# A change to a kernel

A Trainium2 kernel in Tile for eight cores. Each change is traced through the code before it is run; then its result is given, and at the end why.

## The inputs

From the reference program:

~~~python
kernel_name = 'mk_adaln_ffn_d1_seqx_r4_062ded'
~~~

The reference program's inputs, by name, type and shape, before any split over the cores:

~~~text
x: bfloat16 [64, 64, 256]
cond_8: bfloat16 [64, 8]
L0_cond_W_base: bfloat16 [256, 256]
L0_cond_b_base: bfloat16 [256]
L0_cond_As: bfloat16 [8, 16, 256]
L0_cond_Bs: bfloat16 [8, 256, 16]
L0_ffn_gate_w: bfloat16 [8, 256]
L0_ffn_w_gate: bfloat16 [8, 256, 352]
L0_ffn_w_up: bfloat16 [8, 256, 352]
L0_ffn_w_down: bfloat16 [8, 352, 256]
L0_ffn_sw_gate: bfloat16 [256, 704]
L0_ffn_sw_up: bfloat16 [256, 704]
L0_ffn_sw_down: bfloat16 [704, 256]
~~~

## The kernel

This version passes the check below.

~~~python
import concourse.bass as bass
import concourse.tile as tile
from concourse import mybir
from concourse.libnrt import (
    PhysicalAddress,
    get_dma_mask_from_physical,
    logical_to_physical_core_id,
)
BF = mybir.dt.bfloat16
F32 = mybir.dt.float32
ACT = mybir.ActivationFunctionType
OP = mybir.AluOpType
AX = mybir.AxisListType
ET = mybir.EngineType
C = 56
CP = 100
CO = CP - C
EULER = 2.718281828459045
NC8 = [list(range(8))]
ORDER = [0, 4, 1, 5, 2, 6, 3, 7]
def input_shard_spec():
    ax = ("core_a", "core_b", "hbm")
    return {"x": (ax, None, None), "cond_8": (ax, None)}
def kernel(tc, ins, outs):
    nc = tc.nc
    out = outs[0].rearrange("b s d -> (b s) d")
    x = ins["x"].rearrange("b s d -> (b s) d")
    with (
        tc.sbuf_pool(name="const", bufs=1) as cp,
        tc.sbuf_pool(name="work", bufs=3) as wp,
        tc.psum_pool(name="ps", bufs=1) as pp,
        tc.manual_schedule(engines={ET.PE, ET.Activation, ET.DVE, ET.Pool}),
    ):
        ident = cp.tile([128, 128], BF, name="ident")
        nc.gpsimd.memset(ident[:], 1.0)
        nc.gpsimd.affine_select(out=ident[:], in_=ident[:], compare_op=OP.is_equal, fill=0.0, base=0, pattern=[[1, 128]], channel_multiplier=-1)
        xs = cp.tile([128, 4, 256], BF, name="xs")
        nc.sync.dma_start(out=xs[:, 0:2], in_=x[0:256].rearrange("(t p) d -> p t d", p=128))
        nc.scalar.dma_start(out=xs[:, 2:4], in_=x[256:512].rearrange("(t p) d -> p t d", p=128))
        wb = cp.tile([128, 2, 256], BF, name="wb")
        nc.scalar.dma_start(out=wb[:], in_=ins["L0_cond_W_base"].rearrange("(k p) c -> p k c", p=128))
        As = cp.tile([128, 256], BF, name="As")
        nc.sync.dma_start(out=As[:], in_=ins["L0_cond_As"].rearrange("e r c -> (e r) c"))
        Bs = cp.tile([128, 2, 8, 16], BF, name="Bs")
        for k in range(2):
            nc.sync.dma_start(out=Bs[:, k], in_=ins["L0_cond_Bs"][:, k * 128:(k + 1) * 128, :].rearrange("e o r -> o e r"))
        cw = cp.tile([8, 8], BF, name="cw")
        nc.gpsimd.dma_start(out=cw[:], in_=ins["cond_8"][:, :])
        gw = cp.tile([8, 256], BF, name="gw")
        nc.gpsimd.dma_start(out=gw[:], in_=ins["L0_ffn_gate_w"][:, :])
        bb = cp.tile([128, 2], BF, name="bb")
        nc.gpsimd.dma_start(out=bb[:], in_=ins["L0_cond_b_base"].rearrange("(k p) -> p k", p=128))
        swg = cp.tile([128, 2, 704], BF, name="swg")
        nc.sync.dma_start(out=swg[:], in_=ins["L0_ffn_sw_gate"].rearrange("(k p) f -> p k f", p=128))
        swu = cp.tile([128, 2, 704], BF, name="swu")
        nc.sync.dma_start(out=swu[:], in_=ins["L0_ffn_sw_up"].rearrange("(k p) f -> p k f", p=128))
        wg = cp.tile([128, 8, 2, 384], BF, name="wg")
        wu = cp.tile([128, 8, 2, 384], BF, name="wu")
        wd = cp.tile([128, 8, 3, 256], BF, name="wd")
        swd = cp.tile([128, 6, 256], BF, name="swd")
        for e in ORDER:
            nc.sync.dma_start(out=wg[:, e, :, 0:352], in_=ins["L0_ffn_w_gate"][e].rearrange("(k p) f -> p k f", p=128))
            nc.sync.dma_start(out=wu[:, e, :, 0:352], in_=ins["L0_ffn_w_up"][e].rearrange("(k p) f -> p k f", p=128))
            nc.sync.dma_start(out=wd[:, e, 0:2], in_=ins["L0_ffn_w_down"][e, 0:256].rearrange("(k p) d -> p k d", p=128))
            nc.sync.dma_start(out=wd[0:96, e, 2], in_=ins["L0_ffn_w_down"][e, 256:352])
        nc.sync.dma_start(out=swd[:, 0:5], in_=ins["L0_ffn_sw_down"][0:640, :].rearrange("(k p) d -> p k d", p=128))
        nc.sync.dma_start(out=swd[64:128, 5], in_=ins["L0_ffn_sw_down"][640:704, :])
        warm = cp.tile([128, 512], BF, name="warm")
        nc.vector.memset(warm[:], 0.0)
        lut = cp.tile([128, 1], F32, name="lut")
        nc.scalar.activation(lut[:], warm[:, 0:1], ACT.Silu)
        two8 = cp.tile([8, 8], BF, name="two8")
        nc.gpsimd.tensor_scalar(out=two8[:], in0=ident[0:8, 0:8], scalar1=2.0, scalar2=None, op0=OP.mult)
        one = cp.tile([128, 1], BF, name="one")
        nc.gpsimd.memset(one[:], 1.0)
        io8 = cp.tile([128, 8], mybir.dt.uint32, name="io8")
        nc.gpsimd.iota(io8[:], pattern=[[1, 8]], base=0, channel_multiplier=0, allow_small_or_imprecise_dtypes=True)
        ut = cp.tile([128, 128], BF, name="ut")
        nc.gpsimd.memset(ut[:], 1.0)
        nc.gpsimd.affine_select(out=ut[:], in_=ut[:], compare_op=OP.is_gt, fill=0.0, base=0, pattern=[[1, 128]], channel_multiplier=-1)
        iof = cp.tile([128, C], F32, name="iof")
        nc.gpsimd.iota(iof[:], pattern=[[1, C]], base=1, channel_multiplier=0, allow_small_or_imprecise_dtypes=True)
        ioc = [cp.tile([128, C], BF, name=f"ioc{i}") for i in range(2)]
        nc.gpsimd.tensor_copy(ioc[0][:], iof[:])
        nc.gpsimd.tensor_scalar(out=ioc[1][:], in0=iof[:], scalar1=-1.0, scalar2=C + 1.0, op0=OP.mult, op1=OP.add)
        cwx = cp.tile([8, 8, 16], BF, name="cwx")
        nc.gpsimd.tensor_copy(cwx[:], cw[:].unsqueeze(2).to_broadcast([8, 8, 16]))
        sid = cp.tile([128, 2], F32, name="sid")
        nc.gpsimd.iota(sid[:, 0:1], pattern=[[0, 1]], base=1, channel_multiplier=1, allow_small_or_imprecise_dtypes=True)
        nc.gpsimd.tensor_scalar(out=sid[64:128, 0:1], in0=sid[64:128, 0:1], scalar1=-64.0, scalar2=None, op0=OP.add)
        nc.gpsimd.tensor_scalar(out=sid[:, 1:2], in0=sid[:, 0:1], scalar1=-1.0, scalar2=C + 1.0, op0=OP.mult, op1=OP.add)
        ee = cp.tile([128, 32], F32, name="ee")
        nc.gpsimd.memset(ee[:], EULER)
        bbf = cp.tile([128, 2], F32, name="bbf")
        nc.gpsimd.tensor_copy(bbf[:], bb[:])
        ggb = [cp.tile([128, 3, 2, 64], BF, name=f"ggb{i}") for i in range(4)]
        for i in range(4):
            nc.vector.memset(ggb[i][:], 0.0)
        gs = [cp.tile([128, 512], BF, name=f"gs{j}") for j in range(6)]
        nc.vector.memset(gs[5][0:64], 0.0)
        nc.vector.memset(swd[0:64, 5], 0.0)
        for w in (wg, wu):
            nc.gpsimd.memset(w[:, :, :, 352:384], 0.0)
        swt = cp.tile([128, 2, 2, 64], BF, name="swt")
        nc.gpsimd.tensor_copy(swt[:, :, 0], swg[:, :, 640:704])
        nc.gpsimd.tensor_copy(swt[:, :, 1], swu[:, :, 640:704])
        res = cp.tile([128, 4, 256], F32, name="res")
        xg = [cp.tile([128, 2, 8, CP], BF, name=f"xg{g}") for g in range(2)]
        nc.gpsimd.memset(xg[0][:, :, :, C:CP], 0.0)
        pK = pp.tile([128, 512], F32, name="pK", tag="po", bufs=2)
        for _ in range(5):
            nc.tensor.matmul(pK[:], warm[:, 0:128], warm[:], start=True, stop=True)
        xT = cp.tile([128, 2, 512], BF, name="xT")
        def x_transpose(c):
            pX = pp.tile([128, 512], BF, name="pX", tag="pg", bufs=2)
            for t in range(4):
                nc.tensor.transpose(pX[:, t * 128:(t + 1) * 128], xs[:, t, c * 128:(c + 1) * 128], ident[:])
            nc.vector.tensor_copy(xT[:, c], pX[:])
        WT = [cp.tile([128, 2, 128], BF, name=f"WT{m}") for m in range(2)]
        def w_transpose(m):
            pW = pp.tile([128, 2, 128], BF, name="pW", tag="pW")
            for c in range(2):
                nc.tensor.transpose(pW[:, c], wb[:, m, c * 128:(c + 1) * 128], ident[:])
            nc.scalar.copy(WT[m][:], pW[:])
        x_transpose(0)
        pA = pp.tile([128, 2, 128], BF, name="pA", tag="pA")
        for c in range(2):
            nc.tensor.transpose(pA[:, c], As[:, c * 128:(c + 1) * 128], ident[:])
        AT = cp.tile([128, 2, 128], BF, name="AT")
        nc.scalar.copy(AT[:], pA[:])
        x_transpose(1)
        w_transpose(0)
        pS = pp.tile([128, 8], F32, name="pS", tag="pu", bufs=2)
        wx = cp.tile([128, 8], F32, name="wx")
        nc.tensor.matmul(pS[:], cwx[:].rearrange("p e r -> p (e r)"), two8[:], start=True, stop=True)
        nc.vector.tensor_copy(wx[:], pS[:])
        pH = pp.tile([128, 512], F32, name="pH", tag="pg", bufs=2)
        for c in range(2):
            nc.tensor.matmul(pH[:], AT[:, c], xT[:, c], start=(c == 0), stop=(c == 1))
        w_transpose(1)
        pB = pp.tile([128, 2, 128], BF, name="pB", tag="pu", bufs=2)
        for c in range(2):
            nc.tensor.transpose(pB[:, c], Bs[:, c].rearrange("p e r -> p (e r)"), ident[:])
        BT = cp.tile([128, 2, 128], BF, name="BT")
        nc.scalar.copy(BT[:], pB[:])
        hr = [slice(0, 256), slice(256, 512)]
        hs = [cp.tile([128, 256], BF, name=f"hs{h}") for h in range(2)]
        for h in range(2):
            nc.vector.tensor_tensor(
                out=hs[h][:].rearrange("p (b s) -> p b s", b=4),
                in0=pH[:, hr[h]].rearrange("p (b s) -> p b s", b=4),
                in1=wx[:, 4 * h:4 * h + 4].unsqueeze(2).to_broadcast([128, 4, 64]),
                op=OP.mult,
            )
        xp = cp.tile([128, 2, 512], BF, name="xp")
        pY = [[pp.tile([128, 256], F32, name=f"pY{m}{h}", tag=("po", "pu")[m], bufs=2) for h in range(2)] for m in range(2)]
        pG = pp.tile([128, 2, 8], BF, name="pG", tag="pA")
        for c in range(2):
            nc.tensor.transpose(pG[:, c], gw[:, c * 128:(c + 1) * 128], ident[0:8, 0:8])
        gT = cp.tile([128, 2, 8], BF, name="gT")
        for h in range(2):
            for m in range(2):
                for c in range(2):
                    nc.tensor.matmul(pY[m][h][:], WT[m][:, c], xT[:, c, hr[h]], start=(c == 0), stop=False)
            for m in range(2):
                nc.tensor.matmul(pY[m][h][:], BT[:, m], hs[h][:], start=False, stop=True)
                if m:
                    nc.vector.tensor_scalar(out=xp[:, m, hr[h]], in0=pY[m][h][:], scalar1=bbf[:, m:m + 1], scalar2=None, op0=OP.add)
                else:
                    nc.scalar.activation(xp[:, m, hr[h]], pY[m][h][:], ACT.Identity, bias=bbf[:, m:m + 1])
            if h == 0:
                nc.scalar.copy(gT[:], pG[:])
        lg = cp.tile([128, 4, 8], F32, name="lg")
        mx = cp.tile([128, 4, 8], F32, name="mx")
        mask = cp.tile([128, 32], BF, name="mask")
        qc = cp.tile([128, 2, 2, 2, 8], BF, name="qc")
        q, comb = qc[:, :, 0], qc[:, :, 1]
        ex = cp.tile([128, 4, 8], F32, name="ex")
        em = cp.tile([128, 4, 8], F32, name="em")
        pL = pp.tile([128, 4, 8], F32, name="pL", tag="pA")
        def logits(ts):
            for t in ts:
                for c in range(2):
                    nc.tensor.matmul(pL[:, t], xp[:, c, t * 128:(t + 1) * 128], gT[:, c], start=(c == 0), stop=(c == 1))
        def top2():
            ix = cp.tile([128, 4, 8], mybir.dt.uint32, name="ix")
            for t in range(4):
                nc.vector.max(mx[:, t], pL[:, t])
            for t in range(4):
                nc.vector.max_index(ix[:, t], mx[:, t], pL[:, t])
            mk2 = cp.tile([128, 2, 4, 8], BF, name="mk2")
            for j in range(2):
                nc.vector.tensor_tensor(
                    out=mk2[:, j], in0=io8[:].unsqueeze(1).to_broadcast([128, 4, 8]),
                    in1=ix[:, :, j:j + 1].to_broadcast([128, 4, 8]), op=OP.is_equal)
            nc.vector.tensor_tensor(out=mask[:], in0=mk2[:, 0].rearrange("p t e -> p (t e)"), in1=mk2[:, 1].rearrange("p t e -> p (t e)"), op=OP.add)
        def slots():
            pP = pp.tile([128, 32], F32, name="pP", tag="pA")
            nc.tensor.matmul(pP[:], ut[:], mask[:], start=True, stop=True)
            nc.vector.scalar_tensor_tensor(out=q.rearrange("p g t e -> p g (t e)"), in0=pP[:].rearrange("p (g x) -> p g x", g=2), scalar=1.0, in1=mask[:].rearrange("p (g x) -> p g x", g=2), op0=OP.add, op1=OP.mult)
        def weights_exp():
            ls = cp.tile([128, 4, 8], F32, name="ls")
            nc.gpsimd.tensor_tensor(out=ls[:], in0=lg[:], in1=mx[:, :, 0:1].to_broadcast([128, 4, 8]), op=OP.subtract)
            nc.gpsimd.tensor_tensor(out=ex[:].rearrange("p t e -> p (t e)"), in0=ee[:], in1=ls[:].rearrange("p t e -> p (t e)"), op=OP.pow)
            nc.gpsimd.tensor_tensor(out=em[:].rearrange("p t e -> p (t e)"), in0=ex[:].rearrange("p t e -> p (t e)"), in1=mask[:], op=OP.mult)
            nc.gpsimd.memset(xg[1][:, :, :, C:CP], 0.0)
            nc.gpsimd.tensor_copy(res[:], xs[:])
        def weights():
            Z = cp.tile([128, 4], F32, name="Z")
            nc.vector.tensor_reduce(out=Z[:], in_=ex[:], axis=AX.X, op=OP.add)
            den = cp.tile([128, 4], F32, name="den")
            nc.vector.tensor_reduce(out=den[:], in_=em[:], axis=AX.X, op=OP.add)
            nc.vector.scalar_tensor_tensor(out=den[:], in0=Z[:], scalar=1e-20, in1=den[:], op0=OP.mult, op1=OP.add)
            nc.vector.reciprocal(den[:], den[:])
            nc.vector.scalar_tensor_tensor(out=comb, in0=em[:].rearrange("p (g t) e -> p g t e", g=2), scalar=2.5, in1=den[:].rearrange("p (g t) -> p g t", g=2).unsqueeze(3).to_broadcast([128, 2, 2, 8]), op0=OP.mult, op1=OP.mult)
        xk = [cp.tile([128, 2, 256], BF, name=f"xk{i}") for i in range(2)]
        def tokmajor():
            pT = pp.tile([128, 4, 256], BF, name="pT", tag="pW")
            for t in range(4):
                for c in range(2):
                    nc.tensor.transpose(pT[:, t, c * 128:(c + 1) * 128], xp[:, c, t * 128:(t + 1) * 128], ident[:])
            for i in range(2):
                nc.scalar.copy(xk[i][:], pT[:, 2 * i:2 * i + 2])
        def shared_glu(j, between=None):
            if j == 5:
                pg = pp.tile([128, 512], F32, name="pg", tag="pW")
                for c in range(2):
                    nc.tensor.matmul(pg[:], swt[:, c].rearrange("p a f -> p (a f)"), xp[:, c], start=(c == 0), stop=(c == 1))
                sg = wp.tile([128, 512], BF, name="sg", tag="sg")
                nc.scalar.activation(sg[64:128], pg[0:64], ACT.Silu)
                return lambda: nc.vector.tensor_tensor(out=gs[5][64:128], in0=pg[64:128], in1=sg[64:128], op=OP.mult)
            w = slice(j * 128, (j + 1) * 128)
            pg = pp.tile([128, 512], F32, name="pg", tag="pg", bufs=2)
            pu = pp.tile([128, 512], F32, name="pu", tag="pu", bufs=2)
            rs = [slice(0, 512)] if j else [slice(0, 256), slice(256, 512)]
            for i, r in enumerate(rs):
                for c in range(2):
                    nc.tensor.matmul(pg[:, r], swg[:, c, w], xp[:, c, r], start=(c == 0), stop=(c == 1))
                if between:
                    between()
                for c in range(2):
                    nc.tensor.matmul(pu[:, r], swu[:, c, w], xp[:, c, r], start=(c == 0), stop=(c == 1))
                if j == 0 and i == 0:
                    logits(range(4))
            if j == 0:
                top2()
            sg = wp.tile([128, 512], BF, name="sg", tag="sg")
            nc.scalar.activation(sg[:], pg[:], ACT.Silu)
            if j == 0:
                nc.scalar.copy(lg[:], pL[:])
            return lambda: nc.vector.tensor_tensor(out=gs[j][:], in0=pu[:], in1=sg[:], op=OP.mult)
        S = [cp.tile([128, 8, C], BF, name=f"S{t}") for t in range(4)]
        def select(t):
            nc.vector.tensor_tensor(out=S[t][:], in0=ioc[t % 2][:].unsqueeze(1).to_broadcast([128, 8, C]),
                                    in1=q[:, t // 2, t % 2].unsqueeze(2).to_broadcast([128, 8, C]), op=OP.is_equal)
        def gather(t):
            ps = []
            for c in range(2):
                tag = ("pA" if c else "pW") if t else "po"
                pX2 = pp.tile([128, 8, C], F32, name="pX2", tag=tag, bufs=2 if tag == "po" else 1)
                nc.tensor.matmul(pX2[:].rearrange("p e c -> p (e c)"), xk[t // 2][:, t % 2, c * 128:(c + 1) * 128], S[t][:].rearrange("p e c -> p (e c)"), start=True, stop=True)
                ps.append(pX2)
            def place():
                for c in range(2):
                    if t % 2:
                        dst = xg[t // 2][:, c, :, CO:CP]
                        nc.vector.tensor_tensor(out=dst, in0=ps[c][:], in1=dst, op=OP.add)
                    else:
                        nc.scalar.copy(xg[t // 2][:, c, :, 0:C], ps[c][:])
            return place
        Y = [cp.tile([128, 4, 256], BF, name=f"Y{t}") for t in range(4)]
        ST = [cp.tile([128, 4, 128], BF, name=f"ST{t}") for t in range(4)]
        live = {}
        def pair(p):
            a = p[:, :, 0:C]
            return bass.AP(a.tensor, a.offset, [a.ap[0], a.ap[1], (CO, 2), (1, C)])
        def glu(g, n):
            e = ORDER[n]
            pg = pp.tile([128, 3, CP], F32, name="pg", tag="pg", bufs=2)
            pu = pp.tile([128, 3, CP], F32, name="pu", tag="pu", bufs=2)
            for w, p in ((wg, pg), (wu, pu)):
                for j in range(3):
                    for c in range(2):
                        nc.tensor.matmul(p[:, j], w[:, e, c, j * 128:(j + 1) * 128], xg[g][:, c, e], start=(c == 0), stop=(c == 1))
            sg = wp.tile([128, 3, CP], BF, name="sgr", tag="sgr")
            nc.scalar.activation(sg[:], pg[:], ACT.Silu)
            gg = ggb[n % 4]
            nc.vector.tensor_tensor(out=gg[:, :, :, 0:C], in0=pair(pu), in1=pair(sg), op=OP.mult)
            live[g, n] = gg
        def down(g, n):
            e = ORDER[n]
            gg = live.pop((g, n))
            po = pp.tile([128, 256], F32, name="poy", tag="po", bufs=2)
            for j in range(3):
                m = 128 if j < 2 else 96
                nc.tensor.matmul(po[:], gg[:m, j].rearrange("p t c -> p (t c)"), wd[:m, e, j], start=(j == 0), stop=(j == 2))
            r = slice(e // 4 * 64, e // 4 * 64 + 64)
            for tt in range(2):
                nc.scalar.copy(Y[2 * g + tt][r, e % 4], po[tt * 64:(tt + 1) * 64])
        qcT = cp.tile([64, 128], BF, name="qcT")
        qd = tc.dram_tile([64, 128], BF, name="qd")
        qb = [cp.tile([128, 2, 2, 512], BF, name=f"qb{g}") for g in range(2)]
        def spread():
            pQ = pp.tile([64, 128], BF, name="pQ", tag="pA")
            nc.tensor.transpose(pQ[:], qc[:].rearrange("p g a t e -> p (g a t e)"), ident[:])
            nc.scalar.copy(qcT[:], pQ[:])
            nc.sync.dma_start(out=qd[:, :], in_=qcT[:])
            for g in range(2):
                for h in range(2):
                    src = qd[:, :].rearrange("(g a t h i) k -> g h (a t) (i k)", a=2, g=2, t=2, h=2)[g, h]
                    nc.sync.dma_start(out=qb[g][h * 64:(h + 1) * 64].rearrange("p a t x -> p (a t) x"), in_=src.unsqueeze(0).to_broadcast([64, 4, 512]))
        def scatter(t):
            b = qb[t // 2]
            nc.vector.scalar_tensor_tensor(out=ST[t][:].rearrange("p i k -> p (i k)"), in0=b[:, 0, t % 2], scalar=sid[:, t % 2:t % 2 + 1], in1=b[:, 1, t % 2], op0=OP.is_equal, op1=OP.mult)
        over = cp.tile([1, 1], mybir.dt.int32, name="over")
        def count():
            pN = pp.tile([1, 48], F32, name="pN", tag="pA")
            nc.tensor.matmul(pN[:, 0:32], one[:], mask[:], start=True, stop=True)
            for i in range(2):
                nc.tensor.matmul(pN[:, 32:48], one[:], mask[:].rearrange("p (g i e) -> p i g e", i=2, e=8)[:, i], start=(i == 0), stop=(i == 1))
            top = cp.tile([1, 2], F32, name="top")
            nc.vector.tensor_reduce(out=top[:, 0:1], in_=pN[:, 0:32], axis=AX.X, op=OP.max)
            nc.vector.tensor_reduce(out=top[:, 1:2], in_=pN[:, 32:48], axis=AX.X, op=OP.max)
            nc.vector.scalar_tensor_tensor(out=over[:], in0=top[:, 0:1], scalar=float(CO), in1=top[:, 1:2], op0=OP.add, op1=OP.max)
        def overflow():
            nc.vector.memset(sid[:], -1.0)
            co = cp.tile([128, 4, 8], F32, name="co")
            nc.vector.tensor_copy(co[:].rearrange("p (g t) e -> p g t e", g=2), comb)
            go = cp.tile([128, 3, 512], BF, name="go")
            with tc.For_i(0, 8) as e:
                for j in range(3):
                    pg = pp.tile([128, 512], F32, name="pgo", tag="pg", bufs=2)
                    pu = pp.tile([128, 512], F32, name="puo", tag="pu", bufs=2)
                    for w, p in ((wg, pg), (wu, pu)):
                        for c in range(2):
                            nc.tensor.matmul(p[:], w[:, bass.ds(e, 1), c, j * 128:(j + 1) * 128], xp[:, c], start=(c == 0), stop=(c == 1))
                    sg = wp.tile([128, 512], BF, name="sgo", tag="sg")
                    nc.scalar.activation(sg[:], pg[:], ACT.Silu)
                    nc.vector.tensor_tensor(out=go[:, j], in0=pu[:], in1=sg[:], op=OP.mult)
                for t in range(4):
                    po = pp.tile([128, 256], F32, name="poo", tag="pg", bufs=2)
                    for j in range(3):
                        m = 128 if j < 2 else 96
                        nc.tensor.matmul(po[:], go[:m, j, t * 128:(t + 1) * 128], wd[:m, bass.ds(e, 1), j], start=(j == 0), stop=(j == 2))
                    nc.vector.scalar_tensor_tensor(out=res[:, t], in0=po[:], scalar=co[:, t, bass.ds(e, 1)], in1=res[:, t], op0=OP.mult, op1=OP.add)
        pC = {}
        fin = [cp.tile([128, 256], BF, name=f"fin{t}") for t in range(4)]
        recv = [cp.tile([128, 8, 256], BF, name=f"recv{t}") for t in range(4)]
        def bank(t):
            pC[t] = pp.tile([128, 256], F32, name="pC", tag="pA" if t % 2 else "pW")
        def shared_mm(p, t, stop, js=range(6)):
            for j in js:
                nc.tensor.matmul(p[:], gs[j][:, t * 128:(t + 1) * 128], swd[:, j], start=(j == 0), stop=(stop and j == 5))
        def shared_first(t):
            pD = pp.tile([128, 256], F32, name="pD", tag="po", bufs=2)
            shared_mm(pD, t, True)
            return lambda: nc.vector.tensor_tensor(out=res[:, t], in0=pD[:], in1=res[:, t], op=OP.add)
        def shared_into(t, js=range(6)):
            if t not in pC:
                bank(t)
            shared_mm(pC[t], t, False, js)
        def combine(t):
            first = t not in pC
            if first:
                bank(t)
            for i in range(4):
                nc.tensor.matmul(pC[t][:], ST[t][:, i], Y[t][:, i], start=(first and i == 0), stop=(i == 3))
            nc.vector.tensor_tensor(out=fin[t][:], in0=pC[t][:], in1=res[:, t], op=OP.add)
        parts = [(0, slice(0, 8)), (1, slice(0, 8)), (2, slice(0, 2)), (2, slice(2, 4)), (3, slice(0, 2)), (2, slice(4, 8)), (3, slice(2, 4)), (3, slice(4, 8))]
        def exchange(cc, tiles):
            ids = [i for i, (t, _) in enumerate(parts) if t in tiles]
            for arm in tc.SwitchCoreId([ET.Pool], n=512):
                rank = arm.logical % 8
                base = arm.logical - rank
                def engines(r):
                    src, dst = (logical_to_physical_core_id((base + k) % 128, arm.node_id_4 & 1, trn_type="TRN2") for k in (r, 0))
                    return get_dma_mask_from_physical(src, dst)
                pa = PhysicalAddress.from_phys(logical_to_physical_core_id(base % 128, arm.node_id_4 & 1, trn_type="TRN2"))
                mask = engines(rank)
                for t in tiles:
                    (i,) = [i for i in ids if parts[i][0] == t and rank in range(8)[parts[i][1]]]
                    cc.remote_dma(recv[t][:, rank], fin[t][:], remote_sem=cc.sems[i], local_sem=cc.sems[8],
                                  pid=pa.pnc, routing_id=pa.rid, dma_engine_mask=mask)
                if rank == 0:
                    for i in ids:
                        t, r = parts[i]
                        cc.wait_inc(cc.sems[i], sum(engines(k).bit_count() for k in range(8)[r]), acquire=[recv[t][:, r]])
                if 3 in tiles:
                    cc.wait_inc(cc.sems[8], 4 * mask.bit_count(), acquire_for_writing=[f[:] for f in fin], block_collective=True)
            for arm in tc.SwitchCoreId([ET.SP], n=512):
                if arm.logical % 8 == 0:
                    for i in ids:
                        t, r = parts[i]
                        nc.sync.dma_start(out=out.rearrange("(r t p) d -> t p r d", r=8, p=128)[t][:, r], in_=recv[t][:, r])
        with tc.collective(replica_groups=NC8, shared_outs=[r[:] for r in recv], sems=9) as cc:
            shared_glu(0)()
            weights_exp()
            times1 = shared_glu(1)
            slots()
            tokmajor()
            select(0)
            times1()
            times2 = shared_glu(2)
            gather(0)()
            select(1)
            times2()
            places = []
            times3 = shared_glu(3, lambda: places.append(gather(1)))
            places[0]()
            times3()
            shared_glu(4)()
            times5 = shared_glu(5)
            glu(0, 0)
            glu(0, 1)
            weights()
            count()
            glu(0, 2)
            times5()
            down(0, 0)
            glu(0, 3)
            down(0, 1)
            spread()
            select(2)
            worst = nc.values_load(over[0:1, 0:1], min_val=0, max_val=256)
            glu(0, 4)
            down(0, 2)
            gather(2)()
            select(3)
            glu(0, 5)
            down(0, 3)
            gather(3)()
            add0 = shared_first(0)
            add1 = shared_first(1)
            with tc.If(worst > CP):
                overflow()
            add0()
            add1()
            glu(0, 6)
            down(0, 4)
            glu(0, 7)
            down(0, 5)
            scatter(0)
            glu(1, 0)
            down(0, 6)
            scatter(1)
            glu(1, 1)
            down(0, 7)
            glu(1, 2)
            down(1, 0)
            combine(0)
            combine(1)
            exchange(cc, (0, 1))
            for e in range(3, 8):
                glu(1, e)
                down(1, e - 2)
                if e in (4, 5):
                    scatter(e - 2)
            down(1, 6)
            shared_into(2, range(3))
            down(1, 7)
            shared_into(2, range(3, 6))
            combine(2)
            shared_into(3)
            combine(3)
            exchange(cc, (2, 3))
~~~

## The check

Each version is built for the chip and then run in the instruction-level simulator with its race detector on. The run must end, and the outputs must be finite and agree with the reference within bounds. A version can fail by a data race, a semaphore race, a deadlock, NaN or inf, wrong values, a read of memory that it has not written, or a refusal by the build. The simulator fills memory that was never written with NaN and refuses most reads of bytes that still belong to an earlier tile. Tile gives a tile its slot at its first write; tiles of one tag take their slots in the order in which the code first writes them, while other ready work may be reordered; a deadlock over slots is found when the kernel is built. The race detector takes semaphore waits and drains, with what follows from them, as order. Queue order serves between TensorE's matmuls and transposes, except in the row-tile case below; on another engine it does not order a compute instruction's write after an earlier compute instruction's read, whatever the distance. It also counts as data races, when nothing orders them, two engines on one PSUM bank and 32-partition quadrant, reads included; two matmuls from different row tiles of one tiling mode into one bank and quadrant; and two Pool instructions in which different Q7 cores both read or both write the same 16 partitions, the cores being counted from each operand's start partition. A wait on an engine's compute instruction covers its earlier compute instructions. Most reads of SBUF or PSUM bytes last written under another tensor's name are refused, padding included.

## Change 1, to the kernel above

~~~diff
--- before.py
+++ after.py
@@ -203,7 +203,9 @@
             nc.gpsimd.tensor_tensor(out=ls[:], in0=lg[:], in1=mx[:, :, 0:1].to_broadcast([128, 4, 8]), op=OP.subtract)
             nc.gpsimd.tensor_tensor(out=ex[:].rearrange("p t e -> p (t e)"), in0=ee[:], in1=ls[:].rearrange("p t e -> p (t e)"), op=OP.pow)
             nc.gpsimd.tensor_tensor(out=em[:].rearrange("p t e -> p (t e)"), in0=ex[:].rearrange("p t e -> p (t e)"), in1=mask[:], op=OP.mult)
+        def fills():
             nc.gpsimd.memset(xg[1][:, :, :, C:CP], 0.0)
+            select(3)
             nc.gpsimd.tensor_copy(res[:], xs[:])
         def weights():
             Z = cp.tile([128, 4], F32, name="Z")
@@ -251,7 +253,7 @@
             return lambda: nc.vector.tensor_tensor(out=gs[j][:], in0=pu[:], in1=sg[:], op=OP.mult)
         S = [cp.tile([128, 8, C], BF, name=f"S{t}") for t in range(4)]
         def select(t):
-            nc.vector.tensor_tensor(out=S[t][:], in0=ioc[t % 2][:].unsqueeze(1).to_broadcast([128, 8, C]),
+            (nc.gpsimd if t > 1 else nc.vector).tensor_tensor(out=S[t][:], in0=ioc[t % 2][:].unsqueeze(1).to_broadcast([128, 8, C]),
                                     in1=q[:, t // 2, t % 2].unsqueeze(2).to_broadcast([128, 8, C]), op=OP.is_equal)
         def gather(t):
             ps = []
@@ -403,6 +405,8 @@
             times2 = shared_glu(2)
             gather(0)()
             select(1)
+            select(2)
+            fills()
             times2()
             places = []
             times3 = shared_glu(3, lambda: places.append(gather(1)))
@@ -420,12 +424,10 @@
             glu(0, 3)
             down(0, 1)
             spread()
-            select(2)
             worst = nc.values_load(over[0:1, 0:1], min_val=0, max_val=256)
             glu(0, 4)
             down(0, 2)
             gather(2)()
-            select(3)
             glu(0, 5)
             down(0, 3)
             gather(3)()
~~~

### Trace

1. The diff, hunk by hunk.
 - `weights_exp` is cut after `em`. A new `fills()` holds the `xg[1]` memset, `select(3)` and the `res` copy.
 - `select(t)` goes to Pool for t > 1. It touches `S[2]`, `S[3]`, `ioc[0]`, `ioc[1]`, and `q`, which is a slice of `qc`.
 - `select(2)` and `fills()` are called after `select(1)`.
 - The old `select(2)` after `spread()` and `select(3)` after `gather(2)()` are removed. No PSUM tag, pool size or shape changes.

2. Names at call time. `fills` is defined above `select` in `kernel`, but its body runs only in the collective block. By then `def select`, `S`, `res`, `xg` and `xs` are bound. The closure resolves.

3. Does `q` hold data for t = 2 and 3 this early? `slots()` writes `out=q.rearrange("p g t e -> p g (t e)")` over g = 0..1, 2×16 values, in one DVE instruction. It is called before `tokmajor()` and `select(0)`. `select(2)` reads `q[:, 1, 0]` and `select(3)` reads `q[:, 1, 1]`, each 8 values, both written by that instruction. The reader is now Pool, so a DVE→Pool wait is needed. Tile derives it from the `qc` accesses. Pool is not inside a critical section here, so the edge is tracked.

4. The other input. `ioc[0]` comes from a Pool `tensor_copy` and `ioc[1]` from a Pool `tensor_scalar`, both far earlier on Pool. The Trainium skill's GPSIMD page warns that consecutive Pool instructions are no barrier between Q7 cores. Here writer and reader all start at partition 0 and span 128, so core k reads only its own partitions 16k..16k+15. The same-core relation closes the cross-core suspicion, and Tile tracks the RAW as well.

5. Operand legality on Pool. `in0` is [128,8,56] with a zero middle step, `in1` is [128,8,56] with a zero last step, and the output is a dense [128,8,56] bf16. Everything is in SBUF; PSUM, which the skill forbids to GpSimd, is not touched. Is `OP.is_equal` accepted for a Pool `tensor_tensor`? The printed code runs `OP.subtract`, `OP.pow` and `OP.mult` as Pool `tensor_tensor`, and a broadcast `in1` in the subtract. For the comparison the Trainium skill does not say, beyond listing elementwise work as possible and slow. No printed line refuses it; it remains as a residual risk.

6. Values. `ioc[0]` is 1..56, `ioc[1]` is 56..1, and `q` holds slot numbers of at most 128, all exact in bf16. The equality gives 1 or 0 as on DVE. `t % 2` still selects the table, so t = 3 uses the reversed one.

7. `comb` against the Pool reads. `weights()` later writes `comb = qc[:, :, 1]` on DVE, possibly while Pool still reads `q`. Per partition `qc` has, for g = 0, elements 0–15 as `q` and 16–31 as `comb`; for g = 1, 32–47 and 48–63. Pool reads 32–39 and 40–47. The bytes are disjoint, and `q` is never rewritten. No race arises.

8. `xg[1]` and `res`. The memset covers columns 56..99. `gather(2)()` copies into 0..55 on ScalarE and `gather(3)()` adds on 44..99 with DVE; both stay after `fills()` in program order. 44..55 come from the copy and 56..99 from the memset, so all are written. `res` is copied before `add0`, `add1`, `overflow()` and `combine`, its only users.

9. `S[2]` and `S[3]` have separate buffers with one write each. `gather(2)` and `gather(3)` read them on TensorE later, with a Pool→PE edge in place of DVE→PE. No slot is reused, so no WAR exists.

10. Could the new Pool order form a cycle? Pool: subtract, pow, mult, select(2), memset, select(3), copy, later the register load of `over` and the `tc.If`, and then the exchange. select(2) waits on `slots()`, which waits on PE `pP` and on `mask`. Neither needs anything from Pool after `em`; `pP` takes its `pA` slot after `pL`, whose last reader is the ScalarE copy to `lg`. `weights()` waits on `ex` and `em`, ahead of the moved work. The chain is acyclic. DVE and Pool may block each other on the shared port, which costs time only.

11. Weighing. The riskiest new access is Pool's read of `q` just after DVE writes it, closed by the single `slots()` write and Tile's tracked edge. The unclosed point is the builder's view of `is_equal` on Pool, which would show as a refusal. The forecast is a pass.

Verdict before the run: it passes the check (chance of passing: 72 in 100).

### Result

The version was refused by the build.

~~~text
AssertionError: tensor_tensor on nc.gpsimd: is_equal with in0 dt.bfloat16, in1 dt.bfloat16 and out dt.bfloat16 has no Pool-engine datapath: with a floating-point out the Pool engine runs only pow, or add, subtract and mult on floating-point inputs (neuron-cc: NCC_IBIR766 "the Pool engine only supports pow/add/subtract/mult for float TensorTensor", or NCC_IXCG966 / NCC_IXCG083 when in0 is a 32- or 64-bit integer); use nc.vector.tensor_tensor
~~~

## Trying a fix

Step 5 left this open: `select` sends `is_equal` with bf16 `in0`, `in1` and `out` to `nc.gpsimd` for t > 1, where a float output allows only pow, add, subtract and mult. Only that engine choice must go; the other Pool `tensor_tensor` calls use allowed operations.

~~~diff
--- before.py
+++ after.py
@@ -254,5 +254,5 @@
         S = [cp.tile([128, 8, C], BF, name=f"S{t}") for t in range(4)]
         def select(t):
-            (nc.gpsimd if t > 1 else nc.vector).tensor_tensor(out=S[t][:], in0=ioc[t % 2][:].unsqueeze(1).to_broadcast([128, 8, C]),
+            nc.vector.tensor_tensor(out=S[t][:], in0=ioc[t % 2][:].unsqueeze(1).to_broadcast([128, 8, C]),
                                     in1=q[:, t // 2, t % 2].unsqueeze(2).to_broadcast([128, 8, C]), op=OP.is_equal)
         def gather(t):
~~~

All four selections use the DVE form that the passing kernel builds. The early calls and the split `fills()` stay. `select(2)` and `select(3)` need only `q` from `slots()` and the `ioc` tables, and each writes its own `S` buffer, so DVE gains no cyclic wait. The later write of `comb` touches other bytes of `qc`. The remaining risk is a hidden fault in the moved Pool fills, which still precede their users; it weighs little. Chance of passing: 95 in 100.

The patched version passed the check.

The run confirms that `is_equal` on `nc.gpsimd` was what the build refused; the patched version was not run on a chip. The patch cures the fault for the check and adds no order of its own. It gives up the move of `select(2)` and `select(3)` to Pool and restores only that engine choice: the early calls and `fills()` stay and passed together, and neither was tested alone. No other printed Pool `tensor_tensor` needs mending.

## Why change 1 failed

The rule that decides the case comes from the build's message: what Pool's `tensor_tensor` may compute depends on the operation together with the dtypes, and comparisons are outside the list for a floating-point output. Before the change every `select` call was issued through `nc.vector`, which kept its comparison clear of that list. The refusal involves no ordering, slot or value.

On a chip. The build refuses this version, so no program exists and nothing reaches a chip.

The trace in hindsight. Step 5 asked the deciding question, "Is `OP.is_equal` accepted for a Pool `tensor_tensor`?", then closed with "No printed line refuses it; it remains as a residual risk". The absence of a refusing line was taken as leave to pass, and step 11 forecast a pass although it named this as the unclosed point.

The printed kernel gave a hint. Its Pool `tensor_tensor` calls use `OP.subtract`, `OP.pow` and `OP.mult`, while each `tensor_tensor` with `OP.is_equal`, in `top2()` and `select`, is on `nc.vector`. The Pool use of `is_equal` in `affine_select` is another instruction and proves nothing here. The hint is not proof, and the operation list for those operand dtypes would have settled it.

Steps 7 and 8 hold against the code on byte ranges and on the order of the fills. The patched version, which keeps the early calls, passed, but it does not test the Pool reads of `q` that steps 3 and 7 discuss, since those reads are on VectorE there.

To carry over. When a change moves a `tensor_tensor` from VectorE to Pool, check its operation and dtypes against what Pool accepts: by this message, a floating-point output allows only pow, or add, subtract and mult on floating-point inputs, so a bfloat16 `is_equal` is refused.
